# A change to a kernel

A Trainium2 kernel in raw Bass. Each change is traced through the code before it is run; then its result is given, and at the end why.

## The inputs

From the reference program:

~~~python
kernel_name = 'mk_macaron_d1_jaxref_r8_c54fbb'
_drawn_inputs = setup_inputs
def setup_inputs(seed: int=0):
    np.random.seed(seed)
    _w = jnp.asarray
    def _L0_attn_setup():
        import jax, jax.numpy as jnp
        import numpy as np
        key = jax.random.key(seed)
        ks = jax.random.split(key, 5)
        B, T, D = (4, 512, 128)
        x = jax.random.normal(ks[0], (B, T, D), dtype=jnp.float32)
        Wqkv = jax.random.normal(ks[1], (D, 3 * D), dtype=jnp.float32) * D ** (-0.5)
        bqkv = jax.random.normal(ks[2], (3 * D,), dtype=jnp.float32) * 0.02
        Wout = jax.random.normal(ks[3], (D, D), dtype=jnp.float32) * D ** (-0.5)
        bout = jax.random.normal(ks[4], (D,), dtype=jnp.float32) * 0.02
        return {'x': x, 'Wqkv': Wqkv, 'bqkv': bqkv, 'Wout': Wout, 'bout': bout}
    _L0_attn_in = _L0_attn_setup()
    def _L0_ffn_setup():
        import jax, jax.numpy as jnp
        import numpy as np
        N_EMBD = 128
        NUM_EXPERTS = 8
        TOP_K = 2
        D_FF = 4 * N_EMBD
        B, S = (4, 256)
        key = jax.random.key(seed)
        ks = jax.random.split(key, 7)
        scale = lambda fan_in: 1.0 / np.sqrt(fan_in)
        x = jax.random.normal(ks[0], (B, S, N_EMBD), dtype=jnp.float32)
        W_router = jax.random.normal(ks[1], (N_EMBD, NUM_EXPERTS), dtype=jnp.float32) * scale(N_EMBD)
        b_router = jnp.zeros((NUM_EXPERTS,), dtype=jnp.float32)
        W1 = jax.random.normal(ks[2], (NUM_EXPERTS, N_EMBD, D_FF), dtype=jnp.float32) * scale(N_EMBD)
        b1 = jnp.zeros((NUM_EXPERTS, D_FF), dtype=jnp.float32)
        W2 = jax.random.normal(ks[3], (NUM_EXPERTS, D_FF, N_EMBD), dtype=jnp.float32) * scale(D_FF)
        b2 = jnpp = jnp.zeros((NUM_EXPERTS, N_EMBD), dtype=jnp.float32)
        return {'x': x, 'W_router': W_router, 'b_router': b_router, 'W1': W1, 'b1': b1, 'W2': W2, 'b2': b2}
    _L0_ffn_in = _L0_ffn_setup()
    _d = {'L0_attn_x': _L0_attn_in['x'], 'L0_attn_Wqkv': _L0_attn_in['Wqkv'], 'L0_attn_bqkv': _L0_attn_in['bqkv'], 'L0_attn_Wout': _L0_attn_in['Wout'], 'L0_attn_bout': _L0_attn_in['bout'], 'L0_ffn_W_router': _L0_ffn_in['W_router'], 'L0_ffn_b_router': _L0_ffn_in['b_router'], 'L0_ffn_W1': _L0_ffn_in['W1'], 'L0_ffn_b1': _L0_ffn_in['b1'], 'L0_ffn_W2': _L0_ffn_in['W2'], 'L0_ffn_b2': _L0_ffn_in['b2']}
    _x0 = _d['L0_attn_x']
    _d['L0_attn_x'] = jax.random.normal(jax.random.fold_in(jax.random.key(seed), 1), (4, 512, 128), dtype=_x0.dtype)
    del _x0
    return _d
def setup_inputs(seed=0):
    import zlib
    import numpy as np
    out = dict(_drawn_inputs(seed))
    spreads = {'L0_ffn_b_router': (0.0, 0.1), 'L0_ffn_b1': (0.0, 0.1), 'L0_ffn_b2': (0.0, 0.1)}
    factors = {'L0_attn_bqkv': 2.812}
    for name, (base, spread) in spreads.items():
        noise = np.random.default_rng([zlib.crc32(name.encode()), seed]).standard_normal(out[name].shape)
        drawn = base * np.exp(spread * noise) if base else spread * noise
        out[name] = jnp.asarray(drawn.astype(out[name].dtype))
    for name, factor in factors.items():
        out[name] = (out[name] * factor).astype(out[name].dtype)
    return out
~~~

## The kernel

This version passes the check below. Parts that the changes do not touch are left out, as marked.

~~~python
from contextlib import ExitStack
import concourse.bass as bass
from concourse import mybir
P = 128
F32 = mybir.dt.float32
F16 = mybir.dt.float16
I32 = mybir.dt.int32
ALU = mybir.AluOpType
ACT = mybir.ActivationFunctionType
AX_X = mybir.AxisListType.X
# ... lines 11 to 18 stand in the diff
    E, _, FF = w1.shape
    CH = FF // P
    TB = SEQ // P
    NT = BATCH * TB
# ... lines 23 to 28 stand in the diff
    first = [sum(tiles[:u]) for u in range(U + 1)]
    MAXT = max(tiles)
    KMAX = max(len(bs) for _, bs in UNITS) * TB
# ... lines 32 to 40 stand in the diff
    GAP = 18
# ... lines 42 to 49 left out
        pick[u] = route1[UNITS[u][1][-1]] + ROUTE_LEN
# ... lines 51 to 64 left out
    down_at = {begin[u] + 2 * j + 2 * AHEAD + 1: (u, j) for u in range(U) for j in range(tiles[u])}
    def due(n, starts, k):
        return [i for i, t in starts.items() if n - t == k]
    x_v = x.rearrange("b (p j) d -> b p j d", j=TB)
    out_v = out.rearrange("b (p j) d -> b p j d", j=TB)
    ROOMS = 2
    room_tiles = [max(tiles[u] for u in range(U) if u % ROOMS == r) for r in range(ROOMS)]
    x_rows = [nc.dram_tensor(f"x_rows{r}", (room_tiles[r] * P, 2 * D), F16, kind="Internal").ap() for r in range(ROOMS)]
    y_rows = [nc.dram_tensor(f"y_rows{u}", (tiles[u] * P, D), F32, kind="Internal").ap() for u in range(U)]
    with ExitStack() as ctx:
        def sb(name, shape, dt=F32):
            return ctx.enter_context(nc.sbuf_tensor(name, shape, dt))
        def sem(name):
            return ctx.enter_context(nc.semaphore(name))
        bank = [ctx.enter_context(nc.psum_tensor(f"bank{i}", [P, 512], F32)) for i in range(8)]
        up_ps = bank[0:3]
        down_ps = bank[3]
# ... lines 82 to 89 stand in the diff
        ones_e = sb("ones_e", [P, E, E])
# ... lines 91 to 93 left out
        steps = sb("steps", [P, KMAX])
# ... lines 95 to 119 stand in the diff
        xnT = sb("xnT", [P, 2, GROUP])
        lg = sb("lg", [P, NT, E])
        t0 = sb("t0", [P, NT, E])
# ... lines 123 to 135 left out
        eid_f = sb("eid_f", [P, MAXT])
        slot_i = sb("slot_i", [P, LAYERS, 2, NT], I32)
        eid = sb("eid", [P, U, MAXT], I32)
        dlt = sb("dlt", [P, LAYERS, NT])
        ex = sb("ex", [P, LAYERS, NT])
        den = sb("den", [P, NT])
        wgt = sb("wgt", [P, LAYERS, 2, NT])
        xT = [sb(f"xT{i}", [P, 2, MAXT * P], F16) for i in range(3)]
        h_s = sb("h_s", [P, 3, 2, FF], F16)
# ... lines 145 to 151 stand in the diff
        wout_b = sb("wout_b", [P, 2, D])
        kv_sum = sb("kv_sum", [P, BATCH])
        a_mv = sb("a_mv", [P, NT, 2])
        a_stats = sb("a_stats", [P, NT, 6])
# ... lines 156 to 162 stand in the diff
        w2_room = w2_raw[:, :, :, :].rearrange("p e c d -> p (e c d)")
        a_xn = w1_room[:, 0:2 * GROUP].rearrange("p (b t d) -> p b t d", b=2, t=TB)
        a_xT = w1_room[:, 2 * GROUP:4 * GROUP].rearrange("p (b n) -> p b n", b=2)
        q32 = w1_room[:, 4 * GROUP:6 * GROUP].rearrange("p (b n) -> p b n", b=2)
        q_sq = w1_room[:, 6 * GROUP:8 * GROUP].rearrange("p (b n) -> p b n", b=2)
# ... lines 168 to 187 stand in the diff
        w2_lo = sem("w2_lo")
        b2_hi = sem("b2_hi")
        b2_ok = sem("b2_ok")
# ... lines 191 to 199 left out
        r_lgc = sem("r_lgc")
# ... lines 201 to 205 left out
        r_eid = sem("r_eid")
# ... lines 207 to 211 left out
        e_hi = sem("e_hi")
        e_lo = sem("e_lo")
        e_down = sem("e_down")
        e_y = sem("e_y")
        y_st = [sem(f"y_st{u}") for u in range(U)]
# ... lines 217 to 227 left out
        a_q = sem("a_q")
# ... lines 229 to 250 left out
        def stores(u):
            return (tiles[u] + 1) // 2
        block = ctx.enter_context(nc.Block())
        @block.sync
# ... lines 255 to 282 stand in the diff
                    sp.wait_ge(e_up, first[u - 2])
                for c, (k, m) in enumerate(chunks(u)):
                    sp.dma_start_transpose(xT[u % 3][:, :, k * P:m * P], x_rows[u % ROOMS][k * P:m * P, :]).then_inc(x_ld[u % 3][c], 16)
            def store_rows(u, k, m):
                sp.wait_ge(e_y, first[u] + m)
                sp.dma_start(y_rows[u][k * P:m * P, :].rearrange("(j p) d -> p j d", p=P), y_sb[u % 2][:, k:m, :]).then_inc(y_st[u], 16)
            def store_out(b):
                sp.wait_ge(c_done, order(1, b) + 1)
                sp.dma_start(out_v[b], res[:, b * TB:(b + 1) * TB, :]).then_inc(out_st, 16)
# ... lines 292 to 300 left out
            sp.wait_ge(out_st, 16 * BATCH)
# ... lines 302 to 319 stand in the diff
                            pattern=[[1, E], [-1, E]], channel_multiplier=0).then_inc(consts, 1)
            g.iota(iota_tile[:, :], [[1, MAXT]], base=0, channel_multiplier=0,
                   allow_small_or_imprecise_dtypes=True).then_inc(consts, 1)
            g.iota(prio[:, :], [[-1, E]], base=E, channel_multiplier=0,
# ... lines 324 to 335 stand in the diff
                pool.wait_ge(r_slot, u + 1)
                if u < ROOMS:
                    pool.wait_ge(x_blank[u], 16)
                else:
                    for c in range(len(chunks(u - ROOMS))):
                        pool.wait_ge(x_ld[(u - ROOMS) % 3][c], 16 * ((u - ROOMS) // 3 + 1))
                for t in range(bs[0] * TB, (bs[-1] + 1) * TB):
                    for c in range(2):
                        g.indirect_dma_start(x_rows[u % ROOMS], bass.IndirectOffsetOnAxis(ap=slot_i[:, l, c, t:t + 1], axis=0),
                                             x_s[:, t, :, :].rearrange("p h d -> p (h d)"), None,
                                             bounds_check=tiles[u] * P - 1, oob_is_err=False).then_inc(s_done[u], 16)
            def gather(u):
                l, bs = UNITS[u]
                pool.wait_ge(y_st[u], 16 * stores(u))
                for b in bs:
# ... lines 351 to 388 stand in the diff
            def route_norm(l, b, t):
                i = order(l, b)
                if t == 0:
                    act.wait_ge(r_s, i + 1)
                    if i >= 2:
# ... lines 394 to 400 stand in the diff
            def route_hi(l, b):
# ... lines 402 to 405 left out
                s.activation(x_s[:, b * TB:(b + 1) * TB, 0, :], xn[:, i % 2, :, :], ACT.Copy).then_inc(r_hi, 1)
            def route_xT(l, b):
# ... lines 408 to 411 left out
                s.activation(xnT[:, i % 2, :], ps_d[:, :], ACT.Copy).then_inc(r_xT, 1)
            def shares(l):
                act.wait_ge(r_dlt, sum(units_in[:l + 1]))
                s.activation(ex[:, l, :], dlt[:, l, :], ACT.Exp).then_inc(r_ex, 1)
            def hidden(u, j):
                q = first[u] + j
                act.wait_ge(e_up, q + 1)
# ... lines 419 to 433 stand in the diff
            def att_norm(b, t):
                if t == 0:
# ... lines 436 to 446 stand in the diff
            def att_xT(b):
                act.wait_ge(a_T, b + 1)
                if b >= 2:
                    act.wait_ge(a_q, b - 1)
                s.activation(a_xT[:, b % 2, :], ps_a[:, :], ACT.Copy).then_inc(a_xTc, 1)
            def att_v(b, h):
# ... lines 453 to 455 left out
                s.activation(v_sb[:, b % 2, 2 * h:2 * h + 2, :],
                             (ps_b, ps_c)[h][:, :].rearrange("p (t n) -> p t n", t=2)[:, :, D:2 * D], ACT.Copy).then_inc(a_v, 1)
# ... lines 458 to 465 left out
            def att_rk(b):
                act.wait_ge(a_kk, 2 * b + 2)
                s.activation(a_root[:, 1, b * TB:(b + 1) * TB], a_sq[:, 1, b * TB:(b + 1) * TB], ACT.Sqrt).then_inc(a_rk, 1)
            def att_q(b):
                act.wait_ge(a_q, b + 1)
                if b >= 2:
                    act.wait_ge(a_y, b - 1)
                s.activation(q32[:, b % 2, :], ps_a[:, :], ACT.Copy).then_inc(a_qe, 1)
            def att_qq(b):
                s.activation(q_sq[:, b % 2, :], ps_a[:, :], ACT.Square).then_inc(a_qe, 1)
# ... lines 476 to 482 stand in the diff
                        route_root(l, b)
# ... lines 484 to 487 left out
                    for b in due(n, starts, 7):
# ... lines 489 to 501 stand in the diff
                    att_norm(b, 0)
# ... lines 503 to 523 left out
                if n == share1:
# ... lines 525 to 532 stand in the diff
            count = [0]
            def link(ins):
# ... lines 535 to 552 stand in the diff
                i = order(l, b)
                for t in range(TB):
                    r = v.bn_stats(stats[:, i * TB + t, :], res[:, b * TB + t, :])
                link(r)
            def route_var(l, b):
# ... lines 558 to 560 left out
                link(r)
                v.tensor_scalar(sq[:, cols(l, b)], mv[:, cols(l, b), 1], EPS, None, ALU.add).then_inc(r_var, 1)
# ... lines 563 to 571 stand in the diff
                tt = slice(b * TB, (b + 1) * TB)
                dve.wait_ge(r_hi, i + 1)
# ... lines 574 to 580 stand in the diff
                N = len(bs) * TB
                pri = prio[:, :].unsqueeze(1).to_broadcast((P, N, E))
                if c == 0:
                    dve.wait_ge(r_lgc, order(l, bs[-1]) + 1)
# ... lines 585 to 620 left out
            def place_experts(u):
                n = tiles[u]
# ... lines 623 to 641 stand in the diff
                    dve.wait_ge(c_got[b], 16 * 2 * TB * (l + 1))
# ... lines 643 to 663 left out
            def att_var(b):
# ... lines 665 to 667 left out
                link(r)
                v.tensor_scalar(a_sq[:, 0, c], a_mv[:, c, 1], EPS, None, ALU.add).then_inc(a_var, 1)
# ... lines 670 to 679 stand in the diff
                    dve.wait_ge(wo_in, 32)
                v.tensor_tensor(res_b[:, b % 2, :, :], res[:, b * TB:(b + 1) * TB, :],
                                b_o[:, :].unsqueeze(1).to_broadcast((P, TB, D)), ALU.add).then_inc(a_rb, 1)
            def att_kxv(b, h):
# ... lines 684 to 686 left out
                v.tensor_tensor(kxv[:, b % 2, 2 * h:2 * h + 2, :],
                                (ps_b, ps_c)[h][:, :].rearrange("p (t n) -> p t n", t=2)[:, :, 0:D],
                                v_sb[:, b % 2, 2 * h:2 * h + 2, :], ALU.mult).then_inc(a_kxv, 1)
# ... lines 690 to 692 left out
            def att_weight(b):
# ... lines 694 to 698 left out
                v.tensor_scalar(wout_b[:, b % 2, :], wout[:, :], kv_sum[:, b:b + 1], None, ALU.mult).then_inc(a_w, 1)
            def att_out(b, h):
# ... lines 701 to 704 left out
                for t in (2 * h, 2 * h + 1):
                    k = b * TB + t
                    r = v.scalar_tensor_tensor(out=res[:, k, :], in0=ps_c[:, t * D:(t + 1) * D], scalar=a_rstd[:, 2, k:k + 1],
                                               in1=res_b[:, b % 2, t, :], op0=ALU.mult, op1=ALU.add)
# ... lines 709 to 716 stand in the diff
                        route_stats(l, b)
# ... lines 718 to 737 left out
                if n == share0 + 1:
# ... lines 739 to 749 stand in the diff
                            combine_first(l, b, k)
# ... lines 751 to 770 left out
                for b in due(n, att, 26):
# ... lines 772 to 798 stand in the diff
                pe.wait_ge(r_xn, i + 1)
# ... lines 800 to 806 stand in the diff
                    r = nc.tensor.transpose(ps_d[:, t * P:(t + 1) * P], xn[:, i % 2, t, :], ident[:, :])
# ... lines 808 to 816 stand in the diff
                pe.wait_ge(r_mask, u + 1)
# ... lines 818 to 820 left out
                for k in range(1, N + 1):
                    r = mm(o[:, k * E:(N + 1) * E], ones16[:, :], m[:, 0:(N + 1 - k) * E], start=False, stop=(k == N), skip_group_check=True)
                r.then_inc(r_pre, 1)
# ... lines 824 to 875 stand in the diff
            def att_kv(b, h):
                if h == 0:
                    pe.wait_ge(a_xTc, b + 1)
# ... lines 879 to 891 stand in the diff
                for t in range(TB):
                    mm(ps_b[:, t:t + 1], q_sq[:, b % 2, t * P:(t + 1) * P], ones[:, :], start=True, stop=True)
# ... lines 894 to 897 left out
            def att_project(b):
                pe.wait_ge(a_w, b + 1)
# ... lines 900 to 906 stand in the diff
                    for b in due(n, starts, 7):
                        route_turn(l, b)
                    for b in due(n, starts, 9):
# ... lines 910 to 919 stand in the diff
# ... lines 920 to 952 left out
~~~

## The check

Each version is built for the chip and then run in the instruction-level simulator with its race detector on. The run must end, and the outputs must be finite and agree with the reference within bounds. A version can fail by a data race, a semaphore race, a deadlock, NaN or inf, wrong values, a read of memory that it has not written, or a refusal by the build. The simulator fills memory that was never written with NaN and refuses most reads of bytes that still belong to an earlier tile.

## Change 1, to the kernel above

~~~diff
--- before.py
+++ after.py
@@ -11,8 +11,8 @@
 EPS = 1e-5
 W1_SCALE = 16.0
 W2_SCALE = 64.0
+HALVED = 0.5 / (W1_SCALE * W2_SCALE)
 FAR = -3.0e38
-OFFSET = 0.5
 UNITS = [(0, (0,)), (0, (1, 2)), (0, (3,)), (1, (0,)), (1, (1,)), (1, (2,)), (1, (3,))]
 def macaron(nc, x, w_qkv, b_qkv, w_out, b_out, w_router, b_router, w1, b1, w2, b2, out):
     BATCH, SEQ, D = x.shape
@@ -23,6 +23,7 @@
     LAYERS = 2
     GROUP = TB * D
     AHEAD = 2
+    HALF = E // 2
     assert D == P
     U = len(UNITS)
     tiles = [E + (2 * SEQ * len(bs) - E) // P for _, bs in UNITS]
@@ -32,9 +33,9 @@
     unit_of = {(l, b): u for u, (l, bs) in enumerate(UNITS) for b in bs}
     units_in = [sum(l == k for l, _ in UNITS) for k in range(LAYERS)]
     ROUTE_LEN, PICK_LEN, ATT_LEN = 11, 7, 27
-    route0 = {0: 0, 1: 11, 2: 15, 3: 26}
-    pick = {0: 11, 1: 26, 2: 37}
-    weight_at = {e: 14 + 2 * e for e in range(E)}
+    route0 = {0: 0, 1: 12, 2: 18, 3: 24}
+    pick = {0: 11, 1: 29, 2: 36}
+    weight_at = {(g, c): 19 + 8 * g + c for g in range(2) for c in range(CH)}
     begin = {0: 34}
     for u in range(1, U):
         begin[u] = begin[u - 1] + 2 * tiles[u - 1]
@@ -82,8 +83,6 @@
         ps_a, ps_b, ps_c, ps_d = bank[4:8]
         res = sb("res", [P, NT, D])
         ident = sb("ident", [P, P])
-        centre = sb("centre", [P, P])
-        lift = sb("lift", [1, P])
         before16 = sb("before16", [P, P], F16)
         ones16 = sb("ones16", [P, P], F16)
         ones = sb("ones", [P, 1])
@@ -95,25 +94,24 @@
         pick2 = sb("pick2", [P, P], F16)
         w1_raw = sb("w1_raw", [P, E, FF])
         w2_raw = sb("w2_raw", [P, E, CH, D])
-        w1_s = sb("w1_s", [P, E, 2, FF], F16)
-        w2_s = sb("w2_s", [P, E, CH, 2, D], F16)
+        w1_s = [[sb(f"w1_s{h}{c}", [P, E * P], F16) for c in range(CH)] for h in range(2)]
+        w2_s = [sb(f"w2_s{c}", [P, E * 2 * D], F16) for c in range(CH)]
         wr = sb("wr", [P, E])
-        wr_c = sb("wr_c", [P, E])
+        wr_top = sb("wr_top", [P, E])
+        b_r = sb("b_r", [P, E])
         wqkv = sb("wqkv", [P, 3 * D])
-        wqkv_c = sb("wqkv_c", [P, 3 * D])
+        wqkv_top = sb("wqkv_top", [P, 3 * D])
         wout = sb("wout", [P, D])
-        br_row = sb("br_row", [1, E])
-        bqkv_row = sb("bqkv_row", [1, 3 * D])
         b_o = sb("b_o", [P, D])
         b2_raw = sb("b2_raw", [64, E * D])
-        b2_s = sb("b2_s", [P, E, D], F16)
+        b2_s = sb("b2_s", [P, E * D], F16)
+        nought = sb("nought", [P, 2 * D], F16)
         R4 = LAYERS * BATCH * TB
         stats = sb("stats", [P, R4, 6])
         mv = sb("mv", [P, R4, 2])
         sq = sb("sq", [P, R4])
         root = sb("root", [P, R4])
         rstd = sb("rstd", [P, R4])
-        level = sb("level", [P, R4])
         shift = sb("shift", [P, R4])
         xn = sb("xn", [P, 2, TB, D])
         x_s = sb("x_s", [P, NT, 2, D], F16)
@@ -145,7 +143,7 @@
         y_sb = [sb(f"y_sb{i}", [P, MAXT, D]) for i in range(2)]
         pairs = sb("pairs", [P, E * FF])
         assert E * FF >= 8 * GROUP
-        b1_row = pairs[0:1, 0:E * FF]
+        w1_top = pairs[:, :].rearrange("p (e f) -> p e f", e=E)
         part, kxv, v_sb, res_b = (pairs[:, 2 * k * GROUP:2 * (k + 1) * GROUP].rearrange("p (b t d) -> p b t d", b=2, t=TB)
                                   for k in range(4))
         k_sq = sb("k_sq", [P, 2 * TB, D])
@@ -156,7 +154,6 @@
         a_sq = sb("a_sq", [P, 3, NT])
         a_root = sb("a_root", [P, 3, NT])
         a_rstd = sb("a_rstd", [P, 3, NT])
-        a_level = sb("a_level", [P, NT])
         a_shift = sb("a_shift", [P, NT])
         assert E * FF >= 8 * GROUP and E * CH * D >= 2 * BATCH * GROUP
         w1_room = w1_raw[:, :, :].rearrange("p e f -> p (e f)")
@@ -168,20 +165,20 @@
         back = w2_room[:, 0:2 * BATCH * GROUP].rearrange("p (b c t d) -> p b c t d", b=BATCH, c=2, t=TB)
         x_in = [sem(f"x_in{b}") for b in range(BATCH)]
         wr_in = sem("wr_in")
-        b1_in = sem("b1_in")
+        br_in = sem("br_in")
         qkv_in = sem("qkv_in")
+        bq_in = sem("bq_in")
         wo_in = sem("wo_in")
         b2_in = sem("b2_in")
-        w1_in = [sem(f"w1_in{e}") for e in range(E)]
-        w2_in = [sem(f"w2_in{e}") for e in range(E)]
+        w1_in = [sem(f"w1_in{g}") for g in range(2)]
+        w2_in = [sem(f"w2_in{g}") for g in range(2)]
+        b1_in = [sem(f"b1_in{g}") for g in range(2)]
         consts = sem("consts")
-        blank = sem("blank")
         x_blank = [sem(f"x_blank{r}") for r in range(ROOMS)]
-        wr_ps = sem("wr_ps")
         wr_ok = sem("wr_ok")
-        qkv_ps = sem("qkv_ps")
-        qkv_ok = sem("qkv_ok")
-        w1_ps = sem("w1_ps")
+        qkv_less = sem("qkv_less")
+        w1_less = sem("w1_less")
+        a_one = sem("a_one")
         w1_hi = sem("w1_hi")
         w1_lo = sem("w1_lo")
         w2_hi = sem("w2_hi")
@@ -255,28 +252,47 @@
         def _(sp):
             def row(ap):
                 return ap.rearrange("(a n) -> a n", a=1)
-            sp.dma_start(res[:, 0:TB, :], x_v[0]).then_inc(x_in[0], 16)
+            def load_x(b):
+                sp.dma_start(res[:, b * TB:(b + 1) * TB, :], x_v[b]).then_inc(x_in[b], 16)
+            def load_up(g):
+                es = slice(g * HALF, (g + 1) * HALF)
+                sp.dma_start(w1_raw[:, es, :], w1[es].rearrange("e d f -> d e f")).then_inc(w1_in[g], 16)
+                sp.dma_start(w1_top[:, es, :], w1[es, 0:1, :].rearrange("e a f -> a e f").to_broadcast((P, HALF, FF))).then_inc(w1_in[g], 16)
+            def load_down(g):
+                for e in range(g * HALF, (g + 1) * HALF):
+                    sp.dma_start(w2_raw[:, e, :, :], w2[e].rearrange("(c p) d -> p c d", p=P)).then_inc(w2_in[g], 16)
+            def load_blank(r):
+                if r == 0:
+                    sp.wait_ge(consts, 1)
+                sp.dma_start(x_rows[r].rearrange("(p j) d -> p j d", p=P),
+                             nought[:, :].unsqueeze(1).to_broadcast((P, room_tiles[r], 2 * D))).then_inc(x_blank[r], 16)
+            def load_b1(g):
+                es = slice(g * HALF, (g + 1) * HALF)
+                sp.wait_ge(w1_less, g + 1)
+                sp.dma_start(w1_raw[0:1, es, :], b1[es].rearrange("(a e) f -> a e f", a=1)).then_inc(b1_in[g], 16)
+            load_x(0)
             sp.dma_start(wr[:, :], w_router).then_inc(wr_in, 16)
-            sp.dma_start(br_row[:, :], row(b_router)).then_inc(wr_in, 16)
-            sp.dma_start(b1_row[:, :], b1.rearrange("(a e) f -> a (e f)", a=1)).then_inc(b1_in, 16)
-            for e in range(E):
-                sp.dma_start(w1_raw[:, e, :], w1[e]).then_inc(w1_in[e], 16)
-                sp.dma_start(w2_raw[:, e, :, :], w2[e].rearrange("(c p) d -> p c d", p=P)).then_inc(w2_in[e], 16)
-                if e < ROOMS:
-                    if e == 0:
-                        sp.wait_ge(blank, 1)
-                    sp.dma_start(x_rows[e].rearrange("(p j) d -> p (j d)", p=P),
-                                 y_sb[0][:, 0:room_tiles[e], :].rearrange("p j d -> p (j d)").bitcast(F16)).then_inc(x_blank[e], 16)
-                if e in (0, 1, 2):
-                    b = e + 1
-                    sp.dma_start(res[:, b * TB:(b + 1) * TB, :], x_v[b]).then_inc(x_in[b], 16)
-                if e == 1:
-                    for half in (0, 32):
-                        sp.dma_start(b2_raw[half:half + 1, :], b2.rearrange("(a e) d -> a (e d)", a=1)).then_inc(b2_in, 16)
+            sp.dma_start(wr_top[:, :], w_router[0:1, :].to_broadcast((P, E))).then_inc(wr_in, 16)
+            sp.dma_start(b_r[:, :], row(b_router).to_broadcast((P, E))).then_inc(br_in, 16)
+            load_up(0)
+            load_x(1)
+            load_down(0)
+            load_blank(0)
+            load_x(2)
+            load_b1(0)
+            for half in (0, 32):
+                sp.dma_start(b2_raw[half:half + 1, :], b2.rearrange("(a e) d -> a (e d)", a=1)).then_inc(b2_in, 16)
+            load_up(1)
+            load_x(3)
+            load_down(1)
+            load_blank(1)
             sp.dma_start(wqkv[:, :], w_qkv).then_inc(qkv_in, 16)
-            sp.dma_start(bqkv_row[:, :], row(b_qkv)).then_inc(qkv_in, 16)
+            sp.dma_start(wqkv_top[:, :], w_qkv[0:1, :].to_broadcast((P, 3 * D))).then_inc(qkv_in, 16)
             sp.dma_start(wout[:, :], w_out).then_inc(wo_in, 16)
             sp.dma_start(b_o[:, :], row(b_out).to_broadcast((P, D))).then_inc(wo_in, 16)
+            load_b1(1)
+            sp.wait_ge(qkv_less, 1)
+            sp.dma_start(wqkv[0:1, :], row(b_qkv)).then_inc(bq_in, 16)
             def load_sorted(u):
                 sp.wait_ge(s_done[u], 16 * 2 * TB * len(UNITS[u][1]))
                 if u >= 3:
@@ -302,18 +318,15 @@
         @block.gpsimd
         def _(pool):
             g = nc.gpsimd
+            g.memset(nought[:, :], 0.0).then_inc(consts, 1)
             g.memset(ident[:, :], 0.0).then_inc(consts, 1)
+            g.memset(xn[:, :, :, 0:1], 1.0).then_inc(consts, 1)
             g.memset(ones16[:, :], 1.0).then_inc(consts, 1)
             g.memset(ones[:, :], 1.0).then_inc(consts, 1)
             g.memset(ones_e[:, :, :], 1.0).then_inc(consts, 1)
-            g.memset(lift[:, :], 1.0 / (D * OFFSET)).then_inc(consts, 1)
-            g.memset(pick2[:, :], 0.0).then_inc(consts, 1)
-            g.memset(b2_s[:, :, :], 0.0).then_inc(consts, 1)
-            pool.wait_ge(consts, 7)
+            pool.wait_ge(consts, 6)
             g.affine_select(out=ident[:, :], in_=ident[:, :], compare_op=ALU.not_equal, fill=1.0, base=0,
                             pattern=[[-1, P]], channel_multiplier=1).then_inc(consts, 1)
-            pool.wait_ge(consts, 8)
-            g.tensor_scalar(centre[:, :], ident[:, :], -1.0 / D, None, ALU.add).then_inc(consts, 1)
             g.affine_select(out=before16[:, :], in_=ones16[:, :], compare_op=ALU.is_gt, fill=0.0, base=0,
                             pattern=[[1, P]], channel_multiplier=-1).then_inc(consts, 1)
             g.affine_select(out=before_e[:, :, :], in_=ones_e[:, :, :], compare_op=ALU.is_gt, fill=0.0, base=0,
@@ -324,12 +337,23 @@
                    allow_small_or_imprecise_dtypes=True).then_inc(consts, 1)
             g.iota(steps[:, :], [[P, KMAX]], base=0, channel_multiplier=0,
                    allow_small_or_imprecise_dtypes=True).then_inc(consts, 1)
-            pool.wait_ge(consts, 14)
+            pool.wait_ge(consts, 12)
             g.memset(steps[:, 0:1], -1.0).then_inc(consts, 1)
-            pool.wait_ge(consts, 15)
+            g.memset(b2_raw[:, :], 0.0).then_inc(consts, 1)
+            g.memset(b2_s[:, :], 0.0).then_inc(consts, 1)
+            g.memset(pick2[:, :], 0.0).then_inc(consts, 1)
+            pool.wait_ge(consts, 16)
             g.memset(pick2[0:1, :], W1_SCALE * W2_SCALE / 16.0).then_inc(consts, 1)
-            pool.wait_ge(consts, 16)
+            pool.wait_ge(consts, 17)
             g.memset(pick2[32:33, :], W1_SCALE * W2_SCALE / 16.0).then_inc(consts, 1)
+            def weight_up_less(g_):
+                pool.wait_ge(w1_in[g_], 32)
+                for e in range(g_ * HALF, (g_ + 1) * HALF):
+                    r = g.tensor_tensor(w1_raw[:, e, :], w1_raw[:, e, :], w1_top[:, e, :], ALU.subtract)
+                r.then_inc(w1_less, 1)
+            def carry_one():
+                pool.wait_ge(w1_lo, 2 * CH)
+                g.memset(a_xn[:, :, :, 0:1], 1.0).then_inc(a_one, 1)
             def scatter(u):
                 l, bs = UNITS[u]
                 pool.wait_ge(r_lo, order(l, bs[-1]) + 1)
@@ -351,38 +375,41 @@
                     if l:
                         pool.wait_ge(c_done, order(0, b) + 1)
                     else:
-                        pool.wait_ge(w2_lo, E)
+                        pool.wait_ge(w2_lo, 2 * CH)
                     for t in range(TB):
                         for c in range(2):
                             g.indirect_dma_start(back[:, b, c, t, :], None, y_rows[u],
                                                  bass.IndirectOffsetOnAxis(ap=slot_i[:, l, c, b * TB + t:b * TB + t + 1], axis=0)
                                                  ).then_inc(c_got[b], 16)
+            pool.wait_ge(consts, 18)
+            weight_up_less(0)
             for n in range(TICKS):
                 for u in due(n, pick, PICK_LEN):
                     scatter(u)
+                    if u == 0:
+                        weight_up_less(1)
+                    if u == 1:
+                        carry_one()
                 for u in range(U):
                     if n == begin[u] + 2 * tiles[u] + 5:
                         gather(u)
         @block.scalar
         def _(act):
             s = nc.scalar
-            def weight_up_hi(e):
-                act.wait_ge(w1_ps, e + 1)
-                s.activation(w1_s[:, e, 0, :], (ps_b, ps_c)[e % 2][:, :], ACT.Copy, scale=W1_SCALE).then_inc(w1_hi, 1)
-            def weight_down_hi(e):
-                act.wait_ge(w2_in[e], 16)
-                s.activation(w2_s[:, e, :, 0, :], w2_raw[:, e, :, :], ACT.Copy, scale=W2_SCALE).then_inc(w2_hi, 1)
-            def fold_router():
-                act.wait_ge(wr_ps, 1)
-                s.activation(wr_c[:, :], ps_d[:, 0:E], ACT.Copy).then_inc(wr_ok, 1)
-            def fold_qkv():
-                act.wait_ge(qkv_ps, 1)
-                s.activation(wqkv_c[:, :], ps_a[:, 0:3 * D], ACT.Copy).then_inc(qkv_ok, 1)
+            def weight_hi(g, c):
+                if c == 0:
+                    act.wait_ge(b1_in[g], 16)
+                es = slice(g * HALF, (g + 1) * HALF)
+                s.activation(w1_s[0][c][:, :].rearrange("p (e f) -> p e f", e=E)[:, es, :], w1_raw[:, es, c * P:(c + 1) * P],
+                             ACT.Copy, scale=W1_SCALE).then_inc(w1_hi, 1)
+                if c == 0:
+                    act.wait_ge(w2_in[g], 16 * HALF)
+                s.activation(w2_s[c][:, :].rearrange("p (e h d) -> p e h d", e=E, h=2)[:, es, 0, :], w2_raw[:, es, c, :],
+                             ACT.Copy, scale=W2_SCALE).then_inc(w2_hi, 1)
             def split_b2():
                 act.wait_ge(b2_in, 32)
-                act.wait_ge(consts, 17)
-                s.activation(b2_s[0:1, :, :].rearrange("p e d -> p (e d)"), b2_raw[0:1, :], ACT.Copy, scale=16.0).then_inc(b2_hi, 1)
-                s.activation(b2_s[32:33, :, :].rearrange("p e d -> p (e d)"), b2_raw[32:33, :], ACT.Copy, scale=16.0).then_inc(b2_hi, 1)
+                act.wait_ge(consts, 18)
+                s.activation(b2_s[0:33, :], b2_raw[0:33, :], ACT.Copy, scale=16.0).then_inc(b2_hi, 1)
             def route_root(l, b):
                 act.wait_ge(r_var, order(l, b) + 1)
                 s.activation(root[:, cols(l, b)], sq[:, cols(l, b)], ACT.Sqrt).then_inc(r_dev, 1)
@@ -394,7 +421,7 @@
                         act.wait_ge(r_T, i - 1)
                         act.wait_ge(r_lo, i - 1)
                 for k in (t, t + 1):
-                    r = s.activation(xn[:, i % 2, k, :], res[:, b * TB + k, :], ACT.Identity,
+                    r = s.activation(xn[:, i % 2, k, 1:D], res[:, b * TB + k, 1:D], ACT.Identity,
                                      scale=rstd[:, i * TB + k:i * TB + k + 1], bias=shift[:, i * TB + k:i * TB + k + 1])
                 if t:
                     r.then_inc(r_xn, 1)
@@ -419,15 +446,6 @@
                 if q >= 3:
                     act.wait_ge(e_down, q - 2)
                 s.activation(h_s[:, q % 3, 0, :], up_ps[q % 3][:, :], ACT.Relu).then_inc(e_hi, 1)
-            def expert_out(u, j):
-                q = first[u] + j
-                act.wait_ge(e_down, q + 1)
-                if u == 0:
-                    for r in range(ROOMS):
-                        act.wait_ge(x_blank[r], 16)
-                if u >= 2:
-                    act.wait_ge(y_st[u - 2], 16 * stores(u - 2))
-                s.activation(y_sb[u % 2][:, j, :], down_ps[:, 0:D], ACT.Copy, scale=1.0 / (W1_SCALE * W2_SCALE)).then_inc(e_y, 1)
             def att_root(b):
                 act.wait_ge(a_var, b + 1)
                 s.activation(a_root[:, 0, b * TB:(b + 1) * TB], a_sq[:, 0, b * TB:(b + 1) * TB], ACT.Sqrt).then_inc(a_dev, 1)
@@ -436,11 +454,11 @@
                     act.wait_ge(a_s, b + 1)
                     if b >= 2:
                         act.wait_ge(a_T, b - 1)
-                    else:
-                        act.wait_ge(w1_ps, E)
+                    elif b == 0:
+                        act.wait_ge(a_one, 1)
                 for k in (t, t + 1):
                     i = b * TB + k
-                    r = s.activation(a_xn[:, b % 2, k, :], res[:, i, :], ACT.Identity,
+                    r = s.activation(a_xn[:, b % 2, k, 1:D], res[:, i, 1:D], ACT.Identity,
                                      scale=a_rstd[:, 0, i:i + 1], bias=a_shift[:, i:i + 1])
                 if t:
                     r.then_inc(a_n, 1)
@@ -476,7 +494,6 @@
             def att_rq(b):
                 act.wait_ge(a_sum, b + 1)
                 s.activation(a_root[:, 2, b * TB:(b + 1) * TB], ps_b[:, 0:TB], ACT.Sqrt).then_inc(a_rq, 1)
-            fold_router()
             for n in range(TICKS):
                 for l, starts in ((0, route0), (1, route1)):
                     for b in due(n, starts, 3):
@@ -489,13 +506,10 @@
                         route_hi(l, b)
                     for b in due(n, starts, 8):
                         route_xT(l, b)
-                for e in due(n, weight_at, 1):
-                    weight_up_hi(e)
-                    weight_down_hi(e)
-                    if e == 1:
+                for g, c in due(n, weight_at, 0):
+                    weight_hi(g, c)
+                    if (g, c) == (0, CH - 1):
                         split_b2()
-                    if e == E - 1:
-                        fold_qkv()
                 for b in due(n, att, 8):
                     att_root(b)
                 for b in due(n, att, 10):
@@ -525,8 +539,6 @@
                     shares(1)
                 if n in up_at:
                     hidden(*up_at[n])
-                if n in down_at:
-                    expert_out(*down_at[n])
         @block.vector
         def _(dve):
             v = nc.vector
@@ -535,18 +547,26 @@
                 count[0] += 1
                 ins.then_inc(chain, 1)
                 dve.wait_ge(chain, count[0])
-            def weight_up_lo(e):
-                dve.wait_ge(w1_hi, e + 1)
-                v.scalar_tensor_tensor(out=w1_s[:, e, 1, :], in0=(ps_b, ps_c)[e % 2][:, :], scalar=W1_SCALE, in1=w1_s[:, e, 0, :],
+            def fold_router():
+                dve.wait_ge(wr_in, 32)
+                v.tensor_tensor(wr[:, :], wr[:, :], wr_top[:, :], ALU.subtract).then_inc(wr_ok, 1)
+            def fold_qkv():
+                dve.wait_ge(qkv_in, 32)
+                v.tensor_tensor(wqkv[:, :], wqkv[:, :], wqkv_top[:, :], ALU.subtract).then_inc(qkv_less, 1)
+            def weight_lo(g, c):
+                es = slice(g * HALF, (g + 1) * HALF)
+                dve.wait_ge(w1_hi, g * CH + c + 1)
+                hi, lo = (w1_s[h][c][:, :].rearrange("p (e f) -> p e f", e=E)[:, es, :] for h in range(2))
+                v.scalar_tensor_tensor(out=lo, in0=w1_raw[:, es, c * P:(c + 1) * P], scalar=W1_SCALE, in1=hi,
                                        op0=ALU.mult, op1=ALU.subtract).then_inc(w1_lo, 1)
-            def weight_down_lo(e):
-                dve.wait_ge(w2_hi, e + 1)
-                v.scalar_tensor_tensor(out=w2_s[:, e, :, 1, :], in0=w2_raw[:, e, :, :], scalar=W2_SCALE, in1=w2_s[:, e, :, 0, :],
+                dve.wait_ge(w2_hi, g * CH + c + 1)
+                hi, lo = (w2_s[c][:, :].rearrange("p (e h d) -> p e h d", e=E, h=2)[:, es, h, :] for h in range(2))
+                v.scalar_tensor_tensor(out=lo, in0=w2_raw[:, es, c, :], scalar=W2_SCALE, in1=hi,
                                        op0=ALU.mult, op1=ALU.subtract).then_inc(w2_lo, 1)
             def split_b2():
-                dve.wait_ge(b2_hi, 2)
-                lo = b2_s[32:33, :, :].rearrange("p e d -> p (e d)")
-                v.scalar_tensor_tensor(out=lo, in0=b2_raw[32:33, :], scalar=16.0, in1=lo, op0=ALU.mult, op1=ALU.subtract).then_inc(b2_ok, 1)
+                dve.wait_ge(b2_hi, 1)
+                v.scalar_tensor_tensor(out=b2_s[32:33, :], in0=b2_raw[32:33, :], scalar=16.0, in1=b2_s[32:33, :],
+                                       op0=ALU.mult, op1=ALU.subtract).then_inc(b2_ok, 1)
             def route_stats(l, b):
                 if l == 0:
                     dve.wait_ge(x_in[b], 16)
@@ -563,9 +583,8 @@
             def route_scale(l, b):
                 c = cols(l, b)
                 dve.wait_ge(r_dev, order(l, b) + 1)
-                v.scalar_tensor_tensor(out=level[:, c], in0=root[:, c], scalar=-OFFSET, in1=mv[:, c, 0], op0=ALU.mult, op1=ALU.add)
                 link(v.reciprocal(rstd[:, c], root[:, c]))
-                v.scalar_tensor_tensor(out=shift[:, c], in0=level[:, c], scalar=-1.0, in1=rstd[:, c],
+                v.scalar_tensor_tensor(out=shift[:, c], in0=mv[:, c, 0], scalar=-1.0, in1=rstd[:, c],
                                        op0=ALU.mult, op1=ALU.mult).then_inc(r_s, 1)
             def route_lo(l, b):
                 i = order(l, b)
@@ -574,7 +593,10 @@
                 v.tensor_tensor(x_s[:, tt, 1, :], xn[:, i % 2, :, :], x_s[:, tt, 0, :], ALU.subtract).then_inc(r_lo, 1)
             def route_logits(l, b):
                 dve.wait_ge(r_lg, order(l, b) + 1)
-                v.tensor_copy(lg[:, b * TB:(b + 1) * TB, :], ps_d[:, 0:TB * E].rearrange("p (t e) -> p t e", e=E)).then_inc(r_lgc, 1)
+                if l == 0 and b == 0:
+                    dve.wait_ge(br_in, 16)
+                v.tensor_tensor(lg[:, b * TB:(b + 1) * TB, :], ps_d[:, 0:TB * E].rearrange("p (t e) -> p t e", e=E),
+                                b_r[:, :].unsqueeze(1).to_broadcast((P, TB, E)), ALU.add).then_inc(r_lgc, 1)
             def choose(u, c):
                 l, bs = UNITS[u]
                 tt = span(u)
@@ -623,19 +645,25 @@
                 link(v.tensor_tensor(t3[0:1, 0:n, :], iota_tile[0:1, 0:n].unsqueeze(2).to_broadcast((1, n, E - 1)),
                                      start_t[0:1, 1:E].unsqueeze(1).to_broadcast((1, n, E - 1)), ALU.is_ge))
                 link(v.tensor_reduce(eid_f[0:1, 0:n], t3[0:1, 0:n, :], AX_X, ALU.add))
-                v.tensor_copy(eid[0:1, u, 0:n], eid_f[0:1, 0:n]).then_inc(r_eid, 1)
+                v.tensor_scalar(eid[0:1, u, 0:n], eid_f[0:1, 0:n], float(P), None, ALU.mult).then_inc(r_eid, 1)
             def weights(l):
                 dve.wait_ge(r_ex, l + 1)
                 link(v.tensor_scalar(den[:, :], ex[:, l, :], 1.0, None, ALU.add))
                 link(v.reciprocal(den[:, :], den[:, :]))
-                v.tensor_scalar(wgt[:, l, 0, :], den[:, :], 0.5, None, ALU.mult)
-                link(v.scalar_tensor_tensor(out=wgt[:, l, 1, :], in0=den[:, :], scalar=0.5, in1=ex[:, l, :],
+                v.tensor_scalar(wgt[:, l, 0, :], den[:, :], HALVED, None, ALU.mult)
+                link(v.scalar_tensor_tensor(out=wgt[:, l, 1, :], in0=den[:, :], scalar=HALVED, in1=ex[:, l, :],
                                             op0=ALU.mult, op1=ALU.mult))
             def residual(u, j):
                 q = first[u] + j
                 dve.wait_ge(e_hi, q + 1)
                 v.scalar_tensor_tensor(out=h_s[:, q % 3, 1, :], in0=up_ps[q % 3][:, :], scalar=0.0, in1=h_s[:, q % 3, 0, :],
                                        op0=ALU.max, op1=ALU.subtract).then_inc(e_lo, 1)
+            def expert_out(u, j):
+                q = first[u] + j
+                dve.wait_ge(e_down, q + 1)
+                if u >= 2:
+                    dve.wait_ge(y_st[u - 2], 16 * stores(u - 2))
+                v.tensor_reduce(y_sb[u % 2][:, j, :], down_ps[:, 0:2 * D].rearrange("p (h d) -> p d h", h=2), AX_X, ALU.add).then_inc(e_y, 1)
             def combine_first(l, b, h):
                 i = order(l, b)
                 if h == 0:
@@ -670,10 +698,8 @@
             def att_scale(b):
                 c = slice(b * TB, (b + 1) * TB)
                 dve.wait_ge(a_dev, b + 1)
-                v.scalar_tensor_tensor(out=a_level[:, c], in0=a_root[:, 0, c], scalar=-OFFSET, in1=a_mv[:, c, 0],
-                                       op0=ALU.mult, op1=ALU.add)
                 link(v.reciprocal(a_rstd[:, 0, c], a_root[:, 0, c]))
-                v.scalar_tensor_tensor(out=a_shift[:, c], in0=a_level[:, c], scalar=-1.0, in1=a_rstd[:, 0, c],
+                v.scalar_tensor_tensor(out=a_shift[:, c], in0=a_mv[:, c, 0], scalar=-1.0, in1=a_rstd[:, 0, c],
                                        op0=ALU.mult, op1=ALU.mult).then_inc(a_s, 1)
             def att_bias(b):
                 if b == 0:
@@ -709,8 +735,8 @@
                 if h:
                     r.then_inc(a_res, 1)
                     dve.wait_ge(a_res, b + 1)
-            v.memset(y_sb[0][:, 0:max(room_tiles), :], 0.0).then_inc(blank, 1)
-            dve.wait_ge(consts, 17)
+            fold_router()
+            dve.wait_ge(consts, 18)
             for n in range(TICKS):
                 for l, starts in ((0, route0), (1, route1)):
                     for b in due(n, starts, 0):
@@ -739,11 +765,12 @@
                     weights(0)
                 if n == share1 + 1:
                     weights(1)
-                for e in due(n, weight_at, 1):
-                    weight_up_lo(e)
-                    weight_down_lo(e)
-                    if e == 1:
+                for g, c in due(n, weight_at, 0):
+                    weight_lo(g, c)
+                    if (g, c) == (0, CH - 1):
                         split_b2()
+                    if (g, c) == (1, CH - 1):
+                        fold_qkv()
                 for l, starts in ((0, att), (1, final)):
                     for k in range(2):
                         for b in due(n, starts, k):
@@ -772,27 +799,11 @@
                     att_out(b, 1)
                 if n in up_at:
                     residual(*up_at[n])
+                if n in down_at:
+                    expert_out(*down_at[n])
         @block.tensor
         def _(pe):
             mm = nc.tensor.matmul
-            def fold_router():
-                pe.wait_ge(consts, 17)
-                pe.wait_ge(wr_in, 32)
-                mm(ps_d[:, 0:E], centre[:, :], wr[:, :], start=True, stop=False)
-                mm(ps_d[:, 0:E], lift[0:1, :], br_row[0:1, :], start=False, stop=True).then_inc(wr_ps, 1)
-            def fold_up(e):
-                pe.wait_ge(w1_in[e], 16)
-                if e == 0:
-                    pe.wait_ge(b1_in, 16)
-                if e >= 2:
-                    pe.wait_ge(w1_lo, e - 1)
-                o = (ps_b, ps_c)[e % 2]
-                mm(o[:, :], centre[:, :], w1_raw[:, e, :], start=True, stop=False)
-                mm(o[:, :], lift[0:1, :], b1_row[0:1, e * FF:(e + 1) * FF], start=False, stop=True).then_inc(w1_ps, 1)
-            def fold_qkv():
-                pe.wait_ge(qkv_in, 32)
-                mm(ps_a[:, 0:3 * D], centre[:, :], wqkv[:, :], start=True, stop=False)
-                mm(ps_a[:, 0:3 * D], lift[0:1, :], bqkv_row[0:1, :], start=False, stop=True).then_inc(qkv_ps, 1)
             def route_turn(l, b):
                 i = order(l, b)
                 u = unit_of[(l, b)]
@@ -800,7 +811,7 @@
                 if i:
                     pe.wait_ge(r_lgc, i)
                 else:
-                    pe.wait_ge(wr_ok, 1)
+                    pe.wait_ge(consts, 18)
                 if u:
                     pe.wait_ge(r_base, u)
                 for t in range(TB):
@@ -808,9 +819,11 @@
                 r.then_inc(r_T, 1)
             def route_logits(l, b):
                 i = order(l, b)
+                if i == 0:
+                    pe.wait_ge(wr_ok, 1)
                 pe.wait_ge(r_xT, i + 1)
                 for t in range(TB):
-                    r = mm(ps_d[:, t * E:(t + 1) * E], xnT[:, i % 2, t * P:(t + 1) * P], wr_c[:, :], start=True, stop=True)
+                    r = mm(ps_d[:, t * E:(t + 1) * E], xnT[:, i % 2, t * P:(t + 1) * P], wr[:, :], start=True, stop=True)
                 r.then_inc(r_lg, 1)
             def count_up(u):
                 N = len(UNITS[u][1]) * TB
@@ -824,52 +837,45 @@
             def load_experts(u):
                 pe.wait_ge(r_eid, u + 1)
                 out_e = []
-                for j in range(0, tiles[u], 8):
+                for j in range(0, tiles[u], 16):
                     out_e += nc.values_load_multi_w_load_instructions(
-                        eid[0:1, u, j:min(j + 8, tiles[u])], engines=(mybir.EngineType.PE,), min_val=0, max_val=E - 1,
-                        skip_runtime_bounds_check_because="an expert is a count of at most E - 1 starts")[1]
+                        eid[0:1, u, j:min(j + 16, tiles[u])], engines=(mybir.EngineType.PE,), min_val=0, max_val=(E - 1) * P,
+                        skip_runtime_bounds_check_because="an expert is a count of at most E - 1 starts, and P times that")[1]
                 return out_e
             def product_up(u, j, e):
                 q = first[u] + j
-                pe.wait_ge(w1_lo, min(j, E - 1) + 1)
+                if u == 0 and j in (0, HALF):
+                    pe.wait_ge(w1_lo, CH * (1 + j // HALF))
                 for c, (k, m) in enumerate(chunks(u)):
                     if j == k:
                         pe.wait_ge(x_ld[u % 3][c], 16 * (u // 3 + 1))
-                if q >= 3:
-                    pe.wait_ge(e_lo, q - 2)
                 x_hi, x_lo = xT[u % 3][:, 0, j * P:(j + 1) * P], xT[u % 3][:, 1, j * P:(j + 1) * P]
                 for c in range(CH):
                     o = up_ps[q % 3][:, c * P:(c + 1) * P]
-                    w = [w1_s[:, bass.ds(e, 1), h, c * P:(c + 1) * P].rearrange("p a f -> p (a f)") for h in range(2)]
-                    mm(o, w[0], x_hi, start=True, stop=False)
-                    mm(o, w[0], x_lo, start=False, stop=False)
-                    r = mm(o, w[1], x_hi, start=False, stop=True)
+                    hi, lo = (w1_s[h][c][:, bass.ds(e, P)] for h in range(2))
+                    mm(o, hi, x_hi, start=True, stop=False)
+                    mm(o, hi, x_lo, start=False, stop=False)
+                    r = mm(o, lo, x_hi, start=False, stop=True)
                 r.then_inc(e_up, 1)
             def product_down(u, j, e):
                 q = first[u] + j
-                if u == 0:
-                    pe.wait_ge(w2_lo, min(j, E - 1) + 1)
+                if u == 0 and j in (0, HALF):
+                    pe.wait_ge(w2_lo, CH * (1 + j // HALF))
+                if q == 0:
                     pe.wait_ge(b2_ok, 1)
-                if q >= 1:
+                    pe.wait_ge(e_lo, 1)
+                else:
                     pe.wait_ge(e_y, q)
-                pe.wait_ge(e_hi, q + 1)
-                o = down_ps[:, 0:D]
-                mm(o, pick2[:, :], b2_s[:, bass.ds(e, 1), :].rearrange("p a d -> p (a d)"), start=True, stop=False)
                 for c in range(CH):
-                    for h in range(2):
-                        w = w2_s[:, bass.ds(e, 1), c, h, :].rearrange("p a d -> p (a d)")
-                        mm(o, h_s[:, q % 3, 0, c * P:(c + 1) * P], w, start=False, stop=False)
-                pe.wait_ge(e_lo, q + 1)
-                for c in range(CH):
-                    w = w2_s[:, bass.ds(e, 1), c, 0, :].rearrange("p a d -> p (a d)")
-                    r = mm(o, h_s[:, q % 3, 1, c * P:(c + 1) * P], w, start=False, stop=(c == CH - 1))
-                r.then_inc(e_down, 1)
+                    w = w2_s[c][:, bass.ds(2 * e, 2 * D)]
+                    mm(down_ps[:, 0:2 * D], h_s[:, q % 3, 0, c * P:(c + 1) * P], w, start=(c == 0), stop=False, skip_group_check=True)
+                    mm(down_ps[:, 0:D], h_s[:, q % 3, 1, c * P:(c + 1) * P], w2_s[c][:, bass.ds(2 * e, D)], start=False, stop=False,
+                       skip_group_check=True)
+                mm(down_ps[:, 0:D], pick2[:, :], b2_s[:, bass.ds(e, D)], start=False, stop=True, skip_group_check=True).then_inc(e_down, 1)
             def att_turn(b):
                 pe.wait_ge(a_n, b + 1)
                 if b:
                     pe.wait_ge(a_qe, 2 * b)
-                else:
-                    pe.wait_ge(qkv_ok, 1)
                 for t in range(TB):
                     r = nc.tensor.transpose(ps_a[:, t * P:(t + 1) * P], a_xn[:, b % 2, t, :], ident[:, :])
                 r.then_inc(a_T, 1)
@@ -879,13 +885,13 @@
                     if b:
                         pe.wait_ge(a_res, b)
                     else:
-                        pe.wait_ge(w1_lo, E)
+                        pe.wait_ge(bq_in, 16)
                 for t in (2 * h, 2 * h + 1):
-                    r = mm((ps_b, ps_c)[h][:, (t % 2) * 2 * D:(t % 2 + 1) * 2 * D], a_xT[:, b % 2, t * P:(t + 1) * P], wqkv_c[:, D:3 * D],
+                    r = mm((ps_b, ps_c)[h][:, (t % 2) * 2 * D:(t % 2 + 1) * 2 * D], a_xT[:, b % 2, t * P:(t + 1) * P], wqkv[:, D:3 * D],
                            start=True, stop=True)
                 r.then_inc(a_kvm, 1)
             def att_query(b):
-                mm(ps_a[:, :], wqkv_c[:, 0:D], a_xT[:, b % 2, :], start=True, stop=True).then_inc(a_q, 1)
+                mm(ps_a[:, :], wqkv[:, 0:D], a_xT[:, b % 2, :], start=True, stop=True).then_inc(a_q, 1)
             def att_sums(b):
                 pe.wait_ge(a_kk, 2 * b + 2)
                 pe.wait_ge(a_qe, 2 * b + 2)
@@ -900,7 +906,6 @@
                 for t in range(TB):
                     r = mm(ps_c[:, t * D:(t + 1) * D], q32[:, b % 2, t * P:(t + 1) * P], wout_b[:, b % 2, :], start=True, stop=True)
                 r.then_inc(a_y, 1)
-            fold_router()
             e_of = {}
             for n in range(TICKS):
                 for l, starts in ((0, route0), (1, route1)):
@@ -910,10 +915,6 @@
                         route_logits(l, b)
                 for u in due(n, pick, 3):
                     count_up(u)
-                for e in due(n, weight_at, 0):
-                    fold_up(e)
-                    if e == E - 1:
-                        fold_qkv()
                 for b in due(n, att, 12):
                     att_turn(b)
                 for h in range(2):
~~~

### Trace

1. The diff, hunk by hunk.
- Constants: `HALVED` replaces `OFFSET`; `HALF = E // 2` = 4.
- Schedule: `route0` becomes {0:0, 1:12, 2:18, 3:24}, `pick` becomes {0:11, 1:29, 2:36}, and `weight_at` is keyed (g, c) at 19 + 8g + c.
- Buffers: `centre`, `lift`, the bias rows and `level` go; `wr_top`, `wqkv_top`, `b_r` and `nought` come; `w1_s`, `w2_s` and `b2_s` change layout; `w1_top` sits on `pairs`.
- Semaphores: `w1_in`, `w2_in` and `b1_in` per half; `br_in`, `bq_in`, `qkv_less`, `w1_less` and `a_one` new; the `*_ps` and `blank` ones removed.
- SP: load order, broadcast loads, `load_b1`, and the row-0 load of `b_qkv`.
- Pool: constants counted to 18, `weight_up_less`, `carry_one`, and `w2_lo` waited to 8.
- ACT: `weight_hi`, `split_b2`; the norms write columns 1:D; `expert_out` leaves.
- DVE: folds by subtraction, `weight_lo`, router bias, `eid` times P, `expert_out` as a reduce.
- PE: folds gone; dynamic slices by element; `e_lo` waits dropped in `product_up`, and in `product_down` after q = 0; the down product is 2·D wide.

2. Constant counting. Increments: `nought` 1, `ident` 2, `xn` 3, `ones16` 4, `ones` 5, `ones_e` 6, which meets the wait for 6. The three affine selects reach 9, and the three iotas 12, the next wait. `steps`, `b2_raw`, `b2_s` and `pick2` reach 16; the two row memsets reach 18. Every printed wait fits.

3. Is `b2_raw` zeroed before its DMA? The SP order is `load_b1(0)`, which has `sp.wait_ge(w1_less, g + 1)`, then the `b2_raw` loads. `weight_up_less(0)` follows `pool.wait_ge(consts, 18)`, so the memset precedes the DMA. Rows 0 to 32, which ACT reads, are all written.

4. Mathematics of the fold. Normalised rows sum to zero, so subtracting weight row 0 leaves the product unchanged and makes row 0 zero. Column 0 then carries 1.0 against the bias in row 0. For the router, row 0 stays zero and `b_r` is added. The memset of `xn` column 0 reaches ACT through `dve.wait_ge(consts, 18)`, then `r_var` and `r_s`. Values agree.

5. Reuse of `w1_raw` and `pairs`. `carry_one` waits `w1_lo` 8, and there is one increment per (g, c), eight in all. `att_norm` for b = 0 waits `a_one`; b = 1 follows on ACT. Readers of `w1_top` finish before `w1_less` 2, then `b1_in[1]`, then ACT's `w1_hi`, then DVE. The later users of `pairs` stand behind that chain.

6. Do the dropped `e_lo` waits leave `h_s` or `up_ps` open? The `up_at` line is left out; taking it as begin + 2j, which matches `AHEAD`, where units follow without a gap `residual(q)` comes at T and `expert_out(q-1)` at T+3, both on DVE. The Trainium skill's PSUM page gives VectorE a strict FIFO queue, and an engine-attached increment fires on completion. So there `pe.wait_ge(e_y, q)` covers `residual(q)`. For `product_up(q)`, the preceding `product_down(q-3)` gives the same cover there; q = 3 rests on `e_lo` 1.

7. Slices. `eid` values run 0 to 896. `bass.ds(2 * e, 2 * D)` ends at 1792 + 256 = 2048, the width of `w2_s[c]`; `bass.ds(e, P)` ends at 1024. In `product_down`, only c = 0 starts, over columns 0:256, and everything later accumulates in that bank. The reduce adds both halves, and `HALVED` divides by 1024. For u = 0, tiles 0 to 3 need at most expert 3, matching `w1_lo` 4, on the basis the old per-tile wait used.

8. Does SP stall on `sp.wait_ge(qkv_less, 1)` before `load_sorted(0)`? DVE's `fold_qkv` is at tick 30, after `weight_lo(1, 3)`. That needs `b1_in[1]`, hence `w1_less` 2, which Pool gives after `scatter(0)` at tick 18. None of these needs sorted rows, so this chain alone is acyclic. Whether DVE reaches tick 30 depends on PE, which is next.

9. The new tick constants on PE. `route_turn` runs at start + 7, and `count_up` at pick + 3.
- b = 0: turn at 7. `count_up(0)`: 11 + 3 = 14.
- b = 1: turn at 19, u = 1, waits `r_base` 1; the count at 14 precedes it.
- b = 2: turn at 25, u = 1, waits `r_base` 1; satisfied.
- b = 3: turn at 24 + 7 = 31. `unit_of[(0, 3)]` is 2, so `pe.wait_ge(r_base, u)` asks for 2.
- `count_up(1)`: 29 + 3 = 32.
Before the change these were 26 + 7 = 33 and 26 + 3 = 29, so the count came first. Now the turn for b = 3 stands ahead of unit 1's count on PE.

10. Can `r_base` reach 2 before `count_up(1)`? The line that increments it is left out. The printed waits ask for u before a turn of unit u, which reads as one increment per earlier unit. `ps_d` is the bank that turns overwrite, and a base is what is derived from the prefix counts that `count_up` ends with `r_pre`. On that reading, unit 1's `r_base` needs `r_pre` 2 from tick 32, while PE is held at tick 31 by a wait for that `r_base`. The tick loop is unrolled in program order, and a wait on PE holds everything behind it. DVE then blocks on `r_pre` at about tick 32 or on the logits of b = 3, and no other engine supplies the increment.

11. If `r_base` were raised earlier, and the count uses `ps_d` as that wait suggests, the count at 32 would fall between the transposes at 31 and the logits at 33 in that bank. The new order would still be unsound there.

12. Weighing. Space shrinks: about 2.5 KiB a partition goes with `centre`, `lift` and the bias rows, and about 0.5 KiB comes with `nought` and `b_r`. Folding and reuse close, and so do the dropped waits where units follow without a gap. The inversion at ticks 31 and 32 does not depend on timing: PE should wait for a count that stands later in its own stream. The forecast is a deadlock; the remaining doubt is the unseen increment of `r_base`.

Verdict before the run: it deadlocks (chance of passing: 10 in 100).

### Result

The version deadlocked.

~~~text
DeadlockException: Deadlock detected!
simulate(): machine quiescent with 54 timeline(s) still parked — deadlock:
  core 0 I-1515: parked on SemWait { wait: SyncWait { sync_type: semaphore, id: 141, ant_name: Some("r_pre"), wait_mode: sem_ge_imm, wait_value: Some(2), wait_reg: None }, receive_overhead_ns: 7 }
  core 0 I-2669: parked on SemWait { wait: SyncWait { sync_type: semaphore, id: 142, ant_name: Some("r_base"), wait_mode: sem_ge_imm, wait_value: Some(2), wait_reg: None }, receive_overhead_ns: 29 }
[cut]
~~~

## Trying a fix

Steps 9 and 10 found this: `r_pre` 2 is `count_up(1)` at tick 32, `r_base` 2 the b = 3 turn at 31; the message is cut. With the waits as they stand, a repair must put the count and, likely, the left-out base first. Shifting units 1 and 2 to their earlier ticks does so.

~~~diff
--- before.py
+++ after.py
@@ -34,6 +34,6 @@
     units_in = [sum(l == k for l, _ in UNITS) for k in range(LAYERS)]
     ROUTE_LEN, PICK_LEN, ATT_LEN = 11, 7, 27
-    route0 = {0: 0, 1: 12, 2: 18, 3: 24}
-    pick = {0: 11, 1: 29, 2: 36}
+    route0 = {0: 0, 1: 12, 2: 15, 3: 26}
+    pick = {0: 11, 1: 26, 2: 37}
     weight_at = {(g, c): 19 + 8 * g + c for g in range(2) for c in range(CH)}
     begin = {0: 34}
~~~

`count_up(1)` moves to tick 29 and the b = 3 turn to 33, the distance that worked before. Unit 2 is picked at 37, eleven ticks after its start, so left-out ticks tied to it keep their order. The turn for b = 2 at 22 follows the b = 1 logits at 21 and waits for their `r_lgc`. The remaining risk is a second fault in the new folds, reused buffers or dropped waits, which the deadlock may have hidden. Chance of passing: 80 in 100.

The patched version passed the check.

The run confirms that the new ticks remove the deadlock in the simulator; the patched version was not run on a chip. They are not a full return to the old tables: b = 1 stays at 12, where it was 11 before the change. Against the failed version, b = 2 and the pick of unit 1 move earlier, while b = 3 and the pick of unit 2 move later. It cures the fault by order, with no check loosened. The place of `r_base` was a guess at left-out lines. The patch gives up the later start of b = 2, the later pick of unit 1, the earlier start of b = 3 and the earlier pick of unit 2. Delaying only b = 3 and unit 2 may be another mend.

## Why change 1 failed

The rule comes from the code: a wait must not stand ahead, on its own engine, of the instruction that its increment needs. What protected these lines before the change was the tick tables alone: they put the count of unit 1 four ticks ahead of the turn for block 3. A chip would hang too, since the cycle lies in the program's waits; this was not run there.

The trace in hindsight. The forecast was right, and steps 9 and 10 decided it; both hold.

Step 10 rested on the left-out line that raises `r_base`; the two parked waits, with the repair that passed, bear its reading out. Step 6 assumed `up_at` to be begin + 2j. Step 11 guessed that the count uses `ps_d`, whose line is left out. Its feared order is absent from the patched version, where the count at 29 precedes the turn at 33 and the logits at 35.

To carry over. When a change retimes a hand-written tick schedule, recompute each call's tick per engine, and check that every wait stands after the same engine's instruction on which its increment depends.
